# A change to a kernel

A Trainium2 kernel in raw Bass. Each change is traced through the code before it is run; then its result is given, and at the end why.

## The inputs

From the reference program:

~~~python
kernel_name = 'mk_gnn_resnorm_d4_gnn_r32_c984d5'
~~~

The reference program's inputs, by name, type and shape:

~~~text
x: float32 [3125, 32]
src: int32 [100000]
dst: int32 [100000]
edge_type_86: int32 [100000]
L0_gnn_weight: float32 [16, 32, 32]
L0_gnn_w_comp: float32 [86, 16]
L0_gnn_self_loop_weight: float32 [32, 32]
L0_gnn_A1_w: float32 [32, 32]
L0_gnn_A1_b: float32 [32]
L0_gnn_A2_w: float32 [32, 32]
L0_gnn_A2_b: float32 [32]
L0_gnn_rel_emb: float32 [86, 32]
L2_gnn_attn_w: float32 [64]
~~~

## The kernel

This version passes the check below. Parts that the changes do not touch are left out, as marked.

~~~python
from contextlib import ExitStack
from math import sqrt
import concourse.bass as bass
from concourse import mybir
F32, I32 = mybir.dt.float32, mybir.dt.int32
I8, BF16, F16, FP8, U8 = mybir.dt.int8, mybir.dt.bfloat16, mybir.dt.float16, mybir.dt.float8e4, mybir.dt.uint8
ALU, ACT, AX = mybir.AluOpType, mybir.ActivationFunctionType, mybir.AxisListType
P = 128
NODES, FEAT = 3125, 32
BLOCKS = -(-NODES // P)
NODES_PAD = BLOCKS * P
EDGES = 100000
TILES = -(-EDGES // P)
RELS, BASES = 86, 16
ROW = 64
BANK = 512
CHUNKS = [(c, min(BANK, NODES - c)) for c in range(0, NODES, BANK)]
PER_BANK = BANK // ROW
STEPS, ALPHA = 10, 0.1
# ... lines 20 to 24 left out
SLOTS = 4
GROUPS = -(-TILES // SLOTS)
WINDOW = SLOTS * P
GROUPED = GROUPS * WINDOW
PAGE = 20
STARTS = (0, 1, 5, 9)
WIDTH = 11
HOTS = WIDTH + 1
PAIR_DSTS = (8, WIDTH, WIDTH, HOTS)
PAIRS = PAGE * BLOCKS
LINE = 7
LINES = GROUPS // LINE
BATCH = 4
BATCHES = GROUPS // BATCH
AHEAD = 21
SIDES = 14
# ... lines 41 to 49 left out
MIXES = BASES + 1
SCORED = FEAT + 1
REL_COLS = SCORED + BASES
SIDE = RELS + PAGE
PROJ = 2 * FEAT + SCORED
PROJ_AT, PROJ_PER_BANK = 100, 5
assert LINES * LINE == GROUPS == BATCHES * BATCH and PAIRS <= BANK and LINE_ROWS * LINE_GROUPS == GROUPS
ADJ_COLS = BLOCKS * P
ADJ_MAX = 8
PARTS = 2 * FEAT + 1
PART_SCALE = 128.0
SET = 4
SETS = -(-BLOCKS // SET)
SUM_AT = 72
SOFT = FEAT + 1
SOFT_SCALE = 8192.0
SOFT_PER_BANK = 7
# ... lines 67 to 70 left out
DEGREES_BEFORE = (5, 15, 16)
SRC_NORM_MAX, DST_NORM_MAX = 0.945, 100.0
SUM_BANKS = 8 - SET
EARLY = 5 * SET
P_REL, P_SUM, P_MAX, P_SOFT, P_OUTDEG, P_PROP = range(6)
ROWS_GATHERED = {P_REL: 3, P_SUM: 1, P_MAX: 2, P_SOFT: 2, P_OUTDEG: 0, P_PROP: 1}
SUM_COLS = {P_REL: FEAT, P_SUM: FEAT + 1, P_SOFT: FEAT + 1, P_OUTDEG: 1, P_PROP: FEAT}
def rows_of(b):
    return min(P, NODES - b * P)
class Chain:
    def __init__(self, eng, sem):
        self.eng, self.sem, self.count, self.loops = eng, sem, 0, []
    def value(self):
        total = self.count
        for var, per_turn, _, _ in self.loops:
            total = var * per_turn + total
        return total
    def link(self, instruction):
        self.step(instruction)
        self.wait()
# ... lines 91 to 104 left out
    def cut(self, cols, dt=F32, n=P, n0=0):
# ... lines 106 to 111 left out
def gnn(nc, x_pad, edges, src_cols, dst_cols, next_cols, bases, dst_rows_in, rel_rows_in, a1_rows, a2_rows, rel_emb_cols,
         weight, w_comp, w_comp_t, self_loop, a1_t, a2_t, rel_emb, attn_w, out):
    ctx = ExitStack()
    with ctx:
        def sb(name, shape, dt=F32):
            return ctx.enter_context(nc.sbuf_tensor(name, shape, dt))
        def sem(name):
            return ctx.enter_context(nc.semaphore(name))
# ... lines 120 to 129 left out
        work = sb("work", [P, BLOCKS, FEAT])
        stat = sb("stat", [P, 4, BLOCKS])
        src_norm = sb("src_norm", [P, BLOCKS])
# ... lines 133 to 146 left out
        eps = sb("eps", [P, 1])
# ... lines 148 to 156 left out
        adj = adj_words[:, :].bitcast(FP8)[:, 0:BLOCKS * ADJ_COLS].rearrange("p (b n) -> p b n", b=BLOCKS)
# ... lines 158 to 211 left out
        nothing = sweep.cut(BANK, BF16, n=1)
        square_sums = sweep.cut(GROUPS)
        HOT_NO_AT = 7 * BANK + 256
        COUNTS, FETCHED, MIXED, MOVED, SMALL = [bank * BANK for bank in (0, 2, 4, 6, 7)]
        dense = Carver(arena, ARENA)
        parts = dense.cut(2 * BLOCKS * (PARTS + 1), F16).rearrange("p (s b c) -> p s b c", s=2, b=BLOCKS)
        restart = dense.cut(BLOCKS * FEAT).rearrange("p (b f) -> p b f", b=BLOCKS)
        keep, unscale = dense.cut(BLOCKS), dense.cut(BLOCKS)
# ... lines 220 to 223 left out
        by_dst = dense.cut(2 * BLOCKS).rearrange("p (e b) -> p e b", e=2)
        spread_of = dense.cut(4)
        score_row = dense.cut(NODES_PAD)
        scaled = dense.cut(2 * BLOCKS * SOFT).rearrange("p (e b c) -> p e b c", e=2, b=BLOCKS)
        soft_parts = dense.cut(BLOCKS * 4 * SOFT, F16).rearrange("p (b h e c) -> p b h e c", b=BLOCKS, h=2, e=2)
# ... lines 229 to 237 left out
        soft_sums = dense.cut(2 * BLOCKS * SOFT).rearrange("p (e b c) -> p e b c", e=2, b=BLOCKS)
        def soft_at(j):
            return (4 + j // SOFT_PER_BANK) * BANK + j % SOFT_PER_BANK * 2 * SOFT
        def all_at(j):
            return soft_at(j) - 4 * BANK
        ps = ctx.enter_context(nc.psum_tensor("ps", [P, 8 * BANK], F32))
        def ps_block(b, cols, n=P, first_bank=0):
            at = first_bank * BANK + b * ROW
            return ps[0:n, at:at + cols]
        def ps_blocks(cols, b0, b1, n=P):
            return ps[0:n, b0 * ROW:b1 * ROW].rearrange("p (b c) -> p b c", c=ROW)[:, :, 0:cols]
        def proj_at(b):
            return b // PROJ_PER_BANK * BANK + b % PROJ_PER_BANK * PROJ_AT
        def proj_blocks(n, first, last):
            banks = ps[:, n * BANK:n * BANK + PROJ_PER_BANK * PROJ_AT].rearrange("p (b c) -> p b c", c=PROJ_AT)
# ... lines 253 to 258 stand in the diff
        vector_steps = sem("vector_steps")
        src_loaded, edges_loaded = sem("src_loaded"), sem("edges_loaded")
        small_out, small_copied = sem("small_out"), sem("small_copied")
        xT_out, xT_ready = sem("xT_out"), sem("xT_ready")
# ... lines 263 to 283 left out
        flags_counted, flags_summed = sem("flags_counted"), sem("flags_summed")
        dense_steps = sem("dense_steps")
        layer_sums, layer_nodes, layer_copied = sem("layer_sums"), sem("layer_nodes"), sem("layer_copied")
        d_root_in, d_root_out = sem("d_root_in"), sem("d_root_out")
# ... lines 288 to 293 stand in the diff
        soft_parts_ready = sem("soft_parts_ready")
        masks_made, scalar_masks = sem("masks_made"), sem("scalar_masks")
        above_ready, above_used = sem("above_ready"), sem("above_used")
        general_steps = sem("general_steps")
# ... lines 298 to 314 left out
        result_ready, stored = sem("result_ready"), sem("stored")
# ... lines 316 to 320 left out
        nth_sum = {p: n + 1 for n, p in enumerate(summed)}
# ... lines 322 to 333 left out
        def _(sp):
# ... lines 335 to 356 left out
            def run_sweep():
# ... lines 358 to 367 left out
                for g in range(GROUPS):
                    if g % LINE == 0:
# ... lines 370 to 373 left out
                        sp.dma_start(lines[0:RELS, c % 2, :], line_table[0:1, of].to_broadcast([RELS, LINE * WINDOW]))\
                          .then_inc(line_in[c % 2], 16)
                        sp.dma_start(lines[RELS:SIDE, c % 2, :], line_table[1:2, of].to_broadcast([PAGE, LINE * WINDOW]))\
# ... lines 377 to 385 left out
                    store_rows(g)
                sp.wait_ge(rows_paged, 16 * GROUPS)
                sp.dma_start(agg[:, 0:BLOCKS - 1, 0:FEAT], agg_table[0:(BLOCKS - 1) * P, :].rearrange("(b p) f -> p b f", p=P))\
                  .then_inc(agg_loaded, 16)
# ... lines 390 to 398 stand in the diff
                dtable = dst_table.rearrange("(b p) c -> p b c", p=P)
                def load_tiles(base):
                    with sp.Fori(0, TILES) as t:
# ... lines 402 to 412 left out
                with sp.Fori(0, STEPS) as s:
# ... lines 414 to 416 left out
                sp.wait_ge(result_ready, 1)
                sp.dma_start(out.rearrange("(b p) f -> p b f", p=P), x[:]).then_inc(stored, 16)
                sp.wait_ge(stored, 16)
# ... lines 420 to 487 left out
        def _(pe):
            pe.wait_ge(inputs_loaded, 16 * LOADS)
            pe.wait_ge(constants_made, CONSTANTS)
            for b in range(BLOCKS):
                mm = nc.tensor.matmul(ps[0:FEAT, b * P:(b + 1) * P], x[:, b, :], ident[:], start=True, stop=True)
                if b % 4 == 3 or b == BLOCKS - 1:
                    mm.then_inc(xT_out, 1)
# ... lines 495 to 499 left out
            for b in range(BLOCKS):
                if b % 4 == 0:
                    pe.wait_ge(xT_ready, b // 4 + 1)
                mm = nc.tensor.matmul(ps[:, proj_at(b):proj_at(b) + PROJ], xT[:, b * P:(b + 1) * P], a12[:],
                                      start=True, stop=True)
                if b % PROJ_PER_BANK == PROJ_PER_BANK - 1:
                    mm.then_inc(projected, 1)
# ... lines 507 to 509 left out
            def run_sweep():
                pe.wait_ge(sweep_cleared, 1)
                def fetch(g):
# ... lines 513 to 517 left out
                    for k in range(SLOTS):
                        at = FETCHED + g % 2 * BANK + k * REL_COLS
                        e = g % LINE * WINDOW + k * P
                        for j in range(3):
                            mm = nc.tensor.matmul(ps[:, at:at + REL_COLS], lines[:, c % 2, e:e + P], side[:, g % SIDES, j, :],
                                                  start=(j == 0), stop=(j == 2))
                    mm.then_inc(fetched, 1)
                def count(g):
# ... lines 526 to 529 left out
                    for k in range(SLOTS):
                        first, end = STARTS[k], STARTS[k] + min(PAIR_DSTS[k], WIDTH)
                        for d0, d1 in ((first, counted_to), (counted_to, end)):
                            if d1 > d0:
                                mm = nc.tensor.matmul(ps[:, at + d0 * BLOCKS:at + d1 * BLOCKS], row_hot[:, h, k, :],
# ... lines 535 to 537 left out
                    if g + 1 < GROUPS:
# ... lines 539 to 541 left out
                        mm = nc.tensor.matmul(ps[:, to:to + BLOCKS], row_hot[:, h, SLOTS - 1, :],
                                              pair_hot[:, h, SLOTS - 1, WIDTH * BLOCKS:HOTS * BLOCKS], start=True, stop=False)
                    mm.then_inc(pairs_used, 1)
                def sum_mixed(g):
                    pe.wait_ge(mixed_ready, g + 1)
                    at, h, u = MIXED + g % 2 * BANK, g % 2, g % AHEAD
                    for q in range(SLOTS):
                        first = STARTS[q] * MIXES
                        mm = nc.tensor.matmul(ps[q * FEAT:(q + 1) * FEAT, at + first:at + first + WIDTH * MIXES],
                                              xp[:, u, q, 0:FEAT], mixed[:, h, q, 0:WIDTH, :].rearrange("p d m -> p (d m)"),
                                              start=True, stop=True, tile_position=(0, q * FEAT))
                    if g + 1 < GROUPS:
                        if g >= 1:
                            pe.wait_ge(sumsT_copied, g)
                        to, q = MIXED + (g + 1) % 2 * BANK, SLOTS - 1
                        mm = nc.tensor.matmul(ps[q * FEAT:(q + 1) * FEAT, to:to + MIXES], xp[:, u, q, 0:FEAT],
                                              mixed[:, h, q, WIDTH, :], start=True, stop=True, tile_position=(0, q * FEAT))
                    mm.then_inc(mixed_used, 1)
                def times_bases(c):
                    pe.wait_ge(sumsT_copied, (c + 1) * BATCH)
                    pe.wait_ge(moved_copied, c)
                    for m in range(MIXES):
                        mm = nc.tensor.matmul(ps[0:BATCH * PAGE, MOVED:MOVED + FEAT], sumsT[:, c % 2, :, m], mix[:, m, :],
                                              start=(m == 0), stop=(m == MIXES - 1))
                    mm.then_inc(moved_out, 1)
                for bank in range(2):
                    nc.tensor.matmul(ps[:, MIXED + bank * BANK:MIXED + bank * BANK + PAGE * MIXES], nothing[:, 0:P],
# ... lines 569 to 576 left out
                    if g % BATCH == 1 and g > BATCH:
                        times_bases(g // BATCH - 1)
                times_bases(BATCHES - 1)
                pe.wait_ge(flags_counted, 1)
# ... lines 581 to 587 stand in the diff
                            pe.wait_ge(set_read, before + (n - SUM_BANKS + 1))
                        spans = [(0, EARLY), (EARLY, BLOCKS)] if n == 0 else [(0, BLOCKS)]
                        for first, last in spans:
                            for j in blocks:
# ... lines 592 to 598 stand in the diff
                        mm.then_inc(set_summed, 1)
                neighbour_sum(0, 1, PARTS)
                pe.wait_ge(s_dst_ready, 1)
                for b in range(BLOCKS):
                    mm = nc.tensor.matmul(ps[:, b * P:(b + 1) * P], s_dst[:, b:b + 1].to_broadcast([P, P]), ident[:],
                                          start=True, stop=True)
                    if b % 4 == 3 or b == BLOCKS - 1:
                        mm.then_inc(score_row_out, 1)
                def bank_first(j):
                    return j % SOFT_PER_BANK == 0
                def bank_last(j):
# ... lines 610 to 618 stand in the diff
                    all_sums(b)
                pe.wait_ge(score_row_copied, len(CHUNKS))
                pe.wait_ge(soft_parts_ready, 2)
                for b in range(BLOCKS):
                    pe.wait_ge(above_ready, b + 1)
                    for j in range(BLOCKS):
                        for h in range(2):
                            mm = nc.tensor.matmul(ps[:, soft_at(j):soft_at(j) + 2 * SOFT],
                                                  above[:, b % MASKS, j * P:(j + 1) * P],
                                                  soft_parts[:, b, h].rearrange("p e c -> p (e c)"),
                                                  start=(b == 0 and h == 0 and bank_first(j)),
                                                  stop=(b == BLOCKS - 1 and h == 1 and bank_last(j)))
# ... lines 631 to 637 stand in the diff
                    mm = nc.tensor.matmul(ps[0:RELS, c * BANK:(c + 1) * BANK], wc[:], wb[:, c * BANK:(c + 1) * BANK],
                                          start=True, stop=True)
                mm.then_inc(relations_out, 1)
                pe.sem_inc(tile_done, 1)
                def edge_sums(p, tile):
                    cols = SUM_COLS[p]
                    for c, w in CHUNKS:
                        nc.tensor.matmul(ps[0:cols, c:c + w], zeros[:, 0:cols], zeros[:, 0:w], start=True, stop=False)
                    with pe.Fori(0, TILES) as t:
                        pe.wait_ge(tile_ready, t + tile + 1)
                        for c, w in CHUNKS:
                            mm = nc.tensor.matmul(ps[0:cols, c:c + w], val[:, 0:cols], hot[:, c:c + w],
                                                  start=False, stop=False)
                        mm.then_inc(tile_done, 1)
                    for c, w in CHUNKS:
                        mm = nc.tensor.matmul(ps[0:cols, c:c + w], zeros[:, 0:cols], zeros[:, 0:w], start=False, stop=True)
                    mm.then_inc(sums_out, 1)
                def to_nodes(p, nth):
                    pe.wait_ge(sums_copied, nth)
                    cols = SUM_COLS[p]
                    for b in range(BLOCKS):
                        mm = nc.tensor.matmul(ps_block(b, cols, rows_of(b)), aggT[0:cols, b * P:b * P + rows_of(b)],
                                              ident[0:cols, 0:cols], start=True, stop=True)
                    mm.then_inc(nodes_out, 1)
                def top_to_nodes(nth):
                    pe.wait_ge(top_ready, nth)
                    for b in range(BLOCKS):
                        n = rows_of(b)
                        mm = nc.tensor.matmul(ps[0:n, b * P:(b + 1) * P], top_g[:, b * P:b * P + n], ident[:],
                                              start=True, stop=True)
                    mm.then_inc(top_out, 1)
                for p in range(P_PROP):
# ... lines 670 to 673 left out
                    if p == P_REL:
# ... lines 675 to 677 left out
                        for b in range(BLOCKS):
                            mm = nc.tensor.matmul(ps[0:FEAT, b * P:(b + 1) * P], last_row[:, b, 0:FEAT], ident[:],
                                                  start=True, stop=True)
                        mm.then_inc(lastT_out, 1)
                        pe.wait_ge(lastT_ready, 1)
                        for b in range(BLOCKS):
                            mm = nc.tensor.matmul(ps_block(b, FEAT), lastT[:, b * P:(b + 1) * P], sl[:],
                                                  start=True, stop=True)
                        mm.then_inc(current_out, 1)
# ... lines 687 to 694 left out
        def _(act):
# ... lines 696 to 701 left out
            for nth, c in enumerate(range(0, NODES_PAD, BANK)):
                w = min(BANK, NODES_PAD - c)
                act.wait_ge(xT_out, nth + 1)
                a.copy(xT[0:FEAT, c:c + w], ps[0:FEAT, c:c + w]).then_inc(xT_ready, 1)
            for n in range(BLOCKS // PROJ_PER_BANK):
                act.wait_ge(projected, n + 1)
                last = a.copy(q_whole[:, n * PROJ_PER_BANK:(n + 1) * PROJ_PER_BANK, :], proj_blocks(n, 2 * FEAT, PROJ))
            last.then_inc(q_made, 1)
            for n in range(BLOCKS // PROJ_PER_BANK):
                own = slice(n * PROJ_PER_BANK, (n + 1) * PROJ_PER_BANK)
                a.copy(rows[:, own, FEAT:ROW], proj_blocks(n, 0, FEAT))
                last = a.copy(dst_rows[:, own, :], proj_blocks(n, FEAT, 2 * FEAT))
            last.then_inc(rows_made, 1)
            def run_sweep():
                act.wait_ge(sweep_cleared, 1)
                def make_rows(g):
# ... lines 718 to 720 left out
                    for k in range(ROWS_BY_SCALAR):
                        last = a.activation(row_hot[:, h, k, :], row_no[:], ACT.Square, bias=row_f[:, g, k:k + 1], scale=-1.0)
                    last.then_inc(row_distances, 1)
                    act.wait_ge(row_distances, g + 1)
                    hot_rows = row_hot[:, h, 0:ROWS_BY_SCALAR].rearrange("p k v -> p (k v)")
                    a.activation(hot_rows, hot_rows, ACT.Relu, bias=1.0, scale=-1.0).then_inc(row_hot_ready, 1)
# ... lines 727 to 775 left out
            def run_dense():
                def root(nth):
                    act.wait_ge(d_root_in, nth)
                    a.activation(stat[:, 2, :], stat[:, 1, :], ACT.Sqrt, bias=eps[:], scale=1.0 / FEAT)\
                     .then_inc(d_root_out, 1)
# ... lines 781 to 785 left out
                first, second, third = DEGREES_BEFORE
                a.activation(spare[:], eps[:], ACT.Sqrt)
                out_degrees(0, first)
                root(1)
                out_degrees(first, second)
                root(2)
                out_degrees(second, third)
                def copy_score_row(first, last):
                    for c in range(first, last):
# ... lines 795 to 797 left out
                def high_parts(nth, e):
                    act.wait_ge(scaled_ready, nth)
                    a.copy(soft_parts[:, :, 0, e, :], scaled[:, e]).then_inc(high_ready, 1)
                a.activation(spare[:], eps[:], ACT.Exp)
                act.wait_ge(arguments_ready, 1)
                a.activation(by_src[:, 1, :], level, ACT.Exp, scale=SLOPE)
                a.activation(by_src[:, 0, :], level, ACT.Exp).then_inc(factors_ready, 1)
# ... lines 805 to 809 left out
                a.activation(by_dst.rearrange("p e b -> p (e b)"), by_dst.rearrange("p e b -> p (e b)"), ACT.Exp)\
                 .then_inc(factors_ready, 1)
                act.wait_ge(score_row_copied, len(CHUNKS))
                done = third
                for n, b in enumerate(BY_SCALAR):
                    if n >= 2:
                        act.wait_ge(above_ready, BY_SCALAR[n - 2] + 1)
                    a.activation(mask_signs[:, 2 + n % 2, 0:NODES], score_row[:, 0:NODES], ACT.Sign, bias=least[:, b:b + 1],
                                 scale=-1.0).then_inc(scalar_masks, 1)
                    if n >= 1:
                        out_degrees(done, done + 1)
                        done += 1
                out_degrees(done, BLOCKS)
# ... lines 823 to 830 stand in the diff
                    nc.scalar.activation(score_g[:, 1:2], score_g[:, 0:1], ACT.Tanh, scale=1.0 / sqrt(FEAT))\
                       .then_inc(weight_out, 1)
                for n in (1, 2):
                    act.wait_ge(root_in, n)
                    nc.scalar.activation(stat[:, 2, :], stat[:, 1, :], ACT.Sqrt, bias=eps[:], scale=1.0 / FEAT)\
# ... lines 836 to 840 left out
                nc.scalar.activation(stat[:, 2, :], stat[:, 1, :], ACT.Sqrt, bias=eps[:], scale=1.0 / FEAT)\
                   .then_inc(root_out, 1)
                act.wait_ge(root_in, 4)
                nc.scalar.activation(src_norm[:], src_norm[:], ACT.Sqrt).then_inc(root_out, 1)
                nc.scalar.activation(dst_norm[:], dst_norm[:], ACT.Sqrt).then_inc(root_out, 1)
                act.wait_ge(root_in, 5)
                nc.scalar.activation(stat[:, 2, :], stat[:, 1, :], ACT.Sqrt, bias=eps[:], scale=1.0 / FEAT)\
# ... lines 848 to 850 left out
        def _(dve):
# ... lines 852 to 854 left out
            def spread(per_node, cols):
                return per_node.unsqueeze(2).to_broadcast([P, BLOCKS, cols])
            def norm_start(link):
                link(v.tensor_reduce(stat[:, 0, :], x[:], AX.X, ALU.add))
                link(v.tensor_scalar(stat[:, 0, :], stat[:, 0, :], -1.0 / FEAT, None, ALU.mult))
                link(v.tensor_tensor(x[:], x[:], spread(stat[:, 0, :], FEAT), ALU.add))
                link(v.tensor_tensor(work[:], x[:], x[:], ALU.mult))
                link(v.tensor_reduce(stat[:, 1, :], work[:], AX.X, ALU.add))
            def norm_end(link):
                link(v.reciprocal(stat[:, 3, :], stat[:, 2, :]))
                link(v.tensor_tensor(x[:], x[:], spread(stat[:, 3, :], FEAT), ALU.mult))
            def split(link, whole, rest, to):
                link(v.tensor_copy(to[0], whole))
                link(v.tensor_tensor(rest, whole, to[0], ALU.subtract))
# ... lines 869 to 946 left out
            def run_sweep():
# ... lines 948 to 956 left out
                def make_line(g):
# ... lines 958 to 960 left out
                    own = lines[:, c % 2, g % LINE * WINDOW:(g % LINE + 1) * WINDOW]
                    v.tensor_scalar(own, own, side_no[0:SIDE, 1:2], None, ALU.is_equal).then_inc(lines_ready, 1)
# ... lines 963 to 968 left out
                def make_pairs(g):
# ... lines 970 to 972 left out
                    for k in range(SLOTS):
# ... lines 974 to 976 left out
                        last = v.tensor_scalar(pair_hot[:, h, k, 0:n], pair_no[:, 0:n], pair_of[:, g, k:k + 1], None,
                                               ALU.is_equal)
                    last.then_inc(pairs_ready, 1)
# ... lines 980 to 982 left out
                def score_edges(g):
# ... lines 984 to 988 left out
                    v.tensor_reduce(score[:, g % 2, :], product, AX.X, ALU.add).then_inc(score_ready, 1)
                def make_mixed(g):
# ... lines 991 to 994 left out
                    v.tensor_tensor(mixed[:, g % 2, :, :, BASES], next_no_ps.unsqueeze(1).to_broadcast(n),
                                    last_off_1[:, g, :].unsqueeze(2).to_broadcast(n), ALU.is_equal)
                    dve.wait_ge(weight_ready, g + 1)
                    link(v.scalar_tensor_tensor(out=weighted, in0=weight_e[:, g % 2, :].unsqueeze(2)
                                                .to_broadcast([P, SLOTS, HOTS]), scalar=0.0, in1=own_hot,
                                                op0=ALU.max, op1=ALU.mult))
                    n = [P, SLOTS, HOTS, BASES]
                    v.tensor_tensor(mixed[:, g % 2, :, :, 0:BASES],
                                    fetched_of(g)[:, :, SCORED:REL_COLS].unsqueeze(2).to_broadcast(n),
                                    weighted.unsqueeze(3).to_broadcast(n), ALU.mult).then_inc(mixed_ready, 1)
# ... lines 1005 to 1018 left out
                link(v.tensor_reduce(flag_parts[:, 1:2], square_sums, AX.X, ALU.max))
# ... lines 1020 to 1024 left out
            def run_dense():
                chain = Chain(dve, dense_steps)
                link = chain.link
                def layer_norm(nth):
                    norm_start(link)
# ... lines 1030 to 1037 stand in the diff
                    blocks = ps[:, sum_at(n, 0):sum_at(n, 0) + SET * to_next].rearrange("p (k c) -> p k c", c=to_next)
# ... lines 1039 to 1044 stand in the diff
                link(v.memset(all_but_lowest, ALL_BUT_LOWEST))
                link(v.memset(above_words[:, :, -(-NODES // 4):NODE_WORDS], 0))
                link(v.tensor_scalar(work[:], agg[:, :, 0:FEAT], 0.0, None, ALU.max))
                link(v.tensor_tensor(x[:], x[:], work[:], ALU.add))
                layer_norm(1)
                for n in range(SETS):
                    b0, b1 = set_blocks(n)
                    link(v.tensor_scalar(parts[:, 1, b0:b1, HIGH], x[:, b0:b1, :], PART_SCALE, None, ALU.mult))
                    link(v.scalar_tensor_tensor(out=parts[:, 1, b0:b1, LOW], in0=x[:, b0:b1, :], scalar=PART_SCALE,
                                                in1=parts[:, 1, b0:b1, HIGH], op0=ALU.mult, op1=ALU.subtract))
                    dve.sem_inc(parts_ready, 1)
                for n in range(SETS):
                    b0, b1 = set_blocks(n)
                    dve.wait_ge(set_summed, n + 1)
                    link(v.tensor_reduce(work[:, b0:b1, :], both_parts(n), AX.X, ALU.add))
                    link(v.tensor_scalar(dst_norm[:, b0:b1].unsqueeze(2), summed(n, COUNT), 1.0, None, ALU.max))
                    dve.sem_inc(set_read, 1)
                    link(v.scalar_tensor_tensor(out=x[:, b0:b1, :], in0=work[:, b0:b1, :], scalar=1.0 / PART_SCALE,
                                                in1=x[:, b0:b1, :], op0=ALU.mult, op1=ALU.add))
                layer_norm(2)
                def own_scores(half, to):
                    w = attn[:, half * FEAT:(half + 1) * FEAT].unsqueeze(1).to_broadcast([P, BLOCKS, FEAT])
                    link(v.tensor_tensor(work[:], x[:], w, ALU.mult))
                    link(v.tensor_reduce(to, work[:], AX.X, ALU.add))
# ... lines 1069 to 1071 left out
                link(v.tensor_reduce(spread_of[:, 0:1], s_src, AX.X, ALU.max))
# ... lines 1073 to 1075 left out
                link(v.tensor_scalar(level, s_src, spread_of[:, 1:2], None, ALU.subtract))
                link(v.tensor_scalar(by_dst[:, 0, :], s_dst, spread_of[:, 1:2], None, ALU.add))
                link(v.scalar_tensor_tensor(out=top, in0=by_dst[:, 0, :], scalar=SLOPE, in1=by_dst[:, 0, :],
                                            op0=ALU.mult, op1=ALU.max))
                link(v.scalar_tensor_tensor(out=by_dst[:, 1, :], in0=by_dst[:, 0, :], scalar=SLOPE, in1=top,
                                            op0=ALU.mult, op1=ALU.subtract))
                link(v.tensor_tensor(by_dst[:, 0, :], by_dst[:, 0, :], top, ALU.subtract))
                dve.sem_inc(arguments_ready, 1)
                dve.wait_ge(factors_ready, 1)
# ... lines 1085 to 1089 left out
                for nth, e in ((1, 1), (2, 0)):
                    dve.wait_ge(high_ready, nth)
                    link(v.tensor_tensor(soft_parts[:, :, 1, e, :], scaled[:, e], soft_parts[:, :, 0, e, :], ALU.subtract))
# ... lines 1093 to 1122 left out
                link(v.tensor_scalar(src_norm[:], src_count, 1.0, None, ALU.max))
                dve.sem_inc(d_root_in, 1)
                dve.wait_ge(d_root_out, 3)
                link(v.tensor_scalar(unscale, src_norm[:], 1.0 / PART_SCALE, None, ALU.mult))
                link(v.reciprocal(stat[:, 0, :], src_norm[:]))
                link(v.tensor_scalar(src_norm[:], stat[:, 0, :], PART_SCALE, None, ALU.mult))
# ... lines 1129 to 1153 stand in the diff
                    link(v.tensor_copy(parts[:, half, b0:b1, HIGH], work[:, b0:b1, :]))
# ... lines 1155 to 1179 stand in the diff
                def layer_norm(_, roots):
                    norm_start(link)
                    dve.sem_inc(root_in, 1)
                    dve.wait_ge(root_out, roots)
                    norm_end(link)
                def sums_to_nodes(p, nth):
                    cols = SUM_COLS[p]
                    dve.wait_ge(sums_out, nth)
                    for c, w in CHUNKS:
                        link(v.tensor_copy(aggT[0:cols, c:c + w], ps[0:cols, c:c + w]))
                    dve.sem_inc(sums_copied, 1)
                    dve.wait_ge(nodes_out, nth)
                    for b in range(0, BLOCKS, PER_BANK):
                        e = min(b + PER_BANK, BLOCKS - 1)
                        if e > b:
                            link(v.tensor_copy(agg[:, b:e, 0:cols], ps_blocks(cols, b, e)))
                    n = rows_of(BLOCKS - 1)
                    link(v.tensor_copy(agg[0:n, BLOCKS - 1:BLOCKS, 0:cols], ps_blocks(cols, BLOCKS - 1, BLOCKS, n)))
                def top_to_nodes(nth):
                    dve.sem_inc(top_ready, 1)
                    dve.wait_ge(top_out, nth)
                    for b in range(BLOCKS):
                        n = rows_of(b)
                        link(v.tensor_reduce(stat[0:n, 3, b:b + 1], ps[0:n, b * P:(b + 1) * P], AX.X, ALU.max))
# ... lines 1204 to 1210 left out
                link(v.memset(stat[:], 0.0))
# ... lines 1212 to 1215 left out
                for c in range(0, FEAT * FEAT, BANK):
# ... lines 1217 to 1354 left out
                dve.sem_inc(result_ready, 1)
# ... lines 1356 to 1376 left out
    after = np.full((GROUPED,), NOWHERE, np.int32)
# ... lines 1378 to 1406 left out
~~~

## The check

Each version is built for the chip and then run in the instruction-level simulator with its race detector on. The run must end, and the outputs must be finite and agree with the reference within bounds. A version can fail by a data race, a semaphore race, a deadlock, NaN or inf, wrong values, a read of memory that it has not written, or a refusal by the build. The simulator fills memory that was never written with NaN and refuses most reads of bytes that still belong to an earlier tile.

## Change 1, to the kernel above

~~~diff
--- before.py
+++ after.py
@@ -253,6 +253,14 @@
             return banks[:, :, first:last]
         def sum_at(n, k):
             return k * BANK if n == 0 else (SET + (n - 1) % SUM_BANKS) * BANK + k * SUM_AT
+        def first_at(j):
+            n = j // SET
+            half = 1 if n == SETS - 1 else n % 2
+            return n // 2 * BANK + half * (BANK // 2) + j % SET * ROW
+        def set_blocks(n):
+            return n * SET, min((n + 1) * SET, BLOCKS)
+        soft_chunks = [(b, min(b + SOFT_PER_BANK, BLOCKS)) for b in range(0, BLOCKS, SOFT_PER_BANK)]
+        normed = soft_chunks + [set_blocks(n) for n in range(SETS)]
         inputs_loaded = sem("inputs_loaded")
         constants_made = sem("constants_made")
         cleared = sem("cleared")
@@ -288,6 +296,7 @@
         parts_ready, set_summed, set_read = sem("parts_ready"), sem("set_summed"), sem("set_read")
         degree_out = sem("degree_out")
         range_in, range_out = sem("range_in"), sem("range_out")
+        all_summed, tail_root_in, tail_root_out = sem("all_summed"), sem("tail_root_in"), sem("tail_root_out")
         s_dst_ready, score_row_out, score_row_copied = sem("s_dst_ready"), sem("score_row_out"), sem("score_row_copied")
         arguments_ready, factors_ready = sem("arguments_ready"), sem("factors_ready")
         scaled_ready, high_ready = sem("scaled_ready"), sem("high_ready")
@@ -390,9 +399,11 @@
                 last = rows_of(BLOCKS - 1)
                 sp.dma_start(agg[0:last, BLOCKS - 1, 0:FEAT], agg_table[(BLOCKS - 1) * P:NODES, :]).then_inc(agg_loaded, 16)
             def run_dense():
-                sp.wait_ge(result_ready, 1)
-                sp.dma_start(out.rearrange("(b p) f -> p b f", p=P), x[:]).then_inc(stored, 16)
-                sp.wait_ge(stored, 16)
+                by_block = out.rearrange("(b p) f -> p b f", p=P)
+                for nth, (b0, b1) in enumerate(((0, EARLY), (EARLY, BLOCKS))):
+                    sp.wait_ge(result_ready, nth + 1)
+                    sp.dma_start(by_block[:, b0:b1, :], x[:, b0:b1, :]).then_inc(stored, 16)
+                sp.wait_ge(stored, 32)
             def run_general():
                 sp.dma_start(rel_rows[:, 0:FEAT], rel_emb).then_inc(embedding_in, 16)
                 table = feat_table.rearrange("(b p) c -> p b c", p=P)
@@ -581,7 +592,25 @@
                 nc.tensor.matmul(ps[:, SMALL:SMALL + 1], ones[:], flag_parts[:, 0:1], start=True, stop=True)\
                   .then_inc(flags_summed, 1)
             def run_dense():
+                def first_propagation():
+                    for nth, (first, last) in enumerate(soft_chunks[0:2]):
+                        pe.wait_ge(parts_ready, SETS + nth + 1)
+                        for j in range(BLOCKS):
+                            for b in range(first, last):
+                                nc.tensor.matmul(ps[:, first_at(j):first_at(j) + 2 * FEAT], adj[:, b, j * P:(j + 1) * P],
+                                                 parts[:, 0, b, 0:2 * FEAT], start=(b == 0 and j % (2 * SET) == 0),
+                                                 stop=False)
+                    pe.wait_ge(parts_ready, SETS + len(soft_chunks))
+                    for n in range(SETS):
+                        for j in range(*set_blocks(n)):
+                            for b in range(soft_chunks[2][0], BLOCKS):
+                                mm = nc.tensor.matmul(ps[:, first_at(j):first_at(j) + 2 * FEAT],
+                                                      adj[:, b, j * P:(j + 1) * P], parts[:, 0, b, 0:2 * FEAT],
+                                                      start=False,
+                                                      stop=(b == BLOCKS - 1 and (j % (2 * SET) == 2 * SET - 1 or j == b)))
+                        mm.then_inc(set_summed, 1)
                 def neighbour_sum(before, half, cols):
+                    parts_before = before if before == 0 else before - SETS + len(soft_chunks)
                     for n in range(SETS):
                         blocks = range(n * SET, min((n + 1) * SET, BLOCKS))
                         if n > SUM_BANKS:
@@ -592,7 +621,7 @@
                                 at = sum_at(n, j % SET)
                                 for b in range(first, last):
                                     if n == 0 and j == 0 and b % SET == 0:
-                                        pe.wait_ge(parts_ready, before + (b // SET + 1))
+                                        pe.wait_ge(parts_ready, parts_before + (b // SET + 1))
                                     mm = nc.tensor.matmul(ps[:, at:at + cols], adj[:, b, j * P:(j + 1) * P],
                                                           parts[:, half, b, 0:cols],
                                                           start=(b == 0), stop=(b == BLOCKS - 1))
@@ -610,9 +639,11 @@
                     return j % SOFT_PER_BANK == SOFT_PER_BANK - 1 or j == BLOCKS - 1
                 def all_sums(b):
                     for j in range(BLOCKS):
-                        nc.tensor.matmul(ps[:, all_at(j):all_at(j) + 2 * SOFT], adj[:, b, j * P:(j + 1) * P],
-                                         soft_parts[:, b, :, 1, :], start=(b == 0 and bank_first(j)),
-                                         stop=(b == BLOCKS - 1 and bank_last(j)))
+                        mm = nc.tensor.matmul(ps[:, all_at(j):all_at(j) + 2 * SOFT], adj[:, b, j * P:(j + 1) * P],
+                                              soft_parts[:, b, :, 1, :], start=(b == 0 and bank_first(j)),
+                                              stop=(b == BLOCKS - 1 and bank_last(j)))
+                    if b == BLOCKS - 1:
+                        mm.then_inc(all_summed, 1)
                 pe.wait_ge(score_row_copied, 4)
                 pe.wait_ge(soft_parts_ready, 1)
                 for b in range(ALL_LEAD):
@@ -631,7 +662,8 @@
                     mm.then_inc(above_used, 1)
                     if b + ALL_LEAD < BLOCKS:
                         all_sums(b + ALL_LEAD)
-                for s in range(STEPS):
+                first_propagation()
+                for s in range(1, STEPS):
                     neighbour_sum((s + 1) * SETS, s % 2, 2 * FEAT)
             def run_general():
                 for c in range(FEAT * FEAT // BANK):
@@ -823,8 +855,10 @@
                 act.wait_ge(d_root_in, 3)
                 a.activation(src_norm[:], src_norm[:], ACT.Sqrt)
                 a.activation(dst_norm[:], dst_norm[:], ACT.Sqrt).then_inc(d_root_out, 1)
-                root(4)
-                root(5)
+                for n, (b0, b1) in enumerate(normed):
+                    act.wait_ge(tail_root_in, n + 1)
+                    a.activation(stat[:, 2, b0:b1], stat[:, 1, b0:b1], ACT.Sqrt, bias=eps[:], scale=1.0 / FEAT)\
+                     .then_inc(tail_root_out, 1)
             def run_general():
                 with act.Fori(0, TILES) as t:
                     act.wait_ge(score_out, t + 1)
@@ -1030,8 +1064,22 @@
                     dve.sem_inc(d_root_in, 1)
                     dve.wait_ge(d_root_out, nth)
                     norm_end(link)
-                def set_blocks(n):
-                    return n * SET, min((n + 1) * SET, BLOCKS)
+                def over(per_node, b0, b1, cols=FEAT):
+                    return per_node[:, b0:b1].unsqueeze(2).to_broadcast([P, b1 - b0, cols])
+                def center(n):
+                    b0, b1 = normed[n]
+                    own = x[:, b0:b1, :]
+                    link(v.tensor_reduce(stat[:, 0, b0:b1], own, AX.X, ALU.add))
+                    link(v.scalar_tensor_tensor(out=own, in0=over(stat[:, 0, :], b0, b1), scalar=-1.0 / FEAT, in1=own,
+                                                op0=ALU.mult, op1=ALU.add))
+                    link(v.tensor_tensor(work[:, b0:b1, :], own, own, ALU.mult))
+                    link(v.tensor_reduce(stat[:, 1, b0:b1], work[:, b0:b1, :], AX.X, ALU.add))
+                    dve.sem_inc(tail_root_in, 1)
+                def scale_rows(n):
+                    b0, b1 = normed[n]
+                    dve.wait_ge(tail_root_out, n + 1)
+                    link(v.reciprocal(stat[:, 3, b0:b1], stat[:, 2, b0:b1]))
+                    link(v.tensor_tensor(x[:, b0:b1, :], x[:, b0:b1, :], over(stat[:, 3, :], b0, b1), ALU.mult))
                 def summed(n, cols):
                     b0, b1 = set_blocks(n)
                     to_next = BANK if n == 0 else SUM_AT
@@ -1039,6 +1087,9 @@
                     return blocks[:, 0:b1 - b0, cols]
                 def both_parts(n):
                     return summed(n, slice(0, 2 * FEAT)).rearrange("p k (h f) -> p k f h", h=2)
+                def first_parts(n):
+                    b0, b1 = set_blocks(n)
+                    return ps[:, first_at(b0):first_at(b0) + (b1 - b0) * ROW].rearrange("p (k h f) -> p k f h", h=2, f=FEAT)
                 HIGH, LOW, COUNT = slice(0, FEAT), slice(FEAT, 2 * FEAT), slice(2 * FEAT, PARTS)
                 dve.wait_ge(agg_loaded, 32)
                 link(v.memset(parts[:, 1, :, COUNT], 1.0))
@@ -1129,25 +1180,39 @@
                 link(v.reciprocal(keep, dst_norm[:]))
                 link(v.scalar_tensor_tensor(out=keep, in0=keep, scalar=1.0 - ALPHA, in1=stat[:, 0, :],
                                             op0=ALU.mult, op1=ALU.mult))
+                positive, total = soft_sums[:, 0], soft_sums[:, 1]
+                dve.wait_ge(all_summed, 1)
+                for b0, b1 in soft_chunks:
+                    every = ps[:, all_at(b0):all_at(b0) + (b1 - b0) * 2 * SOFT].rearrange("p (b h c) -> p b c h", h=2, c=SOFT)
+                    link(v.tensor_reduce(total[:, b0:b1, :], every, AX.X, ALU.add))
+                dve.wait_ge(factors_ready, 2)
                 dve.wait_ge(above_used, BLOCKS)
-                dve.wait_ge(factors_ready, 2)
-                positive, total = soft_sums[:, 0], soft_sums[:, 1]
-                for b0 in range(0, BLOCKS, SOFT_PER_BANK):
-                    b1 = min(b0 + SOFT_PER_BANK, BLOCKS)
+                def soft_start(c):
+                    b0, b1 = soft_chunks[c]
                     sums = ps[:, soft_at(b0):soft_at(b0) + (b1 - b0) * 2 * SOFT].rearrange("p (b e c) -> p b e c", e=2, c=SOFT)
-                    every = ps[:, all_at(b0):all_at(b0) + (b1 - b0) * 2 * SOFT].rearrange("p (b h c) -> p b c h", h=2, c=SOFT)
-                    v.tensor_tensor(positive[:, b0:b1, :], sums[:, :, 0, :],
-                                    by_dst[:, 0, b0:b1].unsqueeze(2).to_broadcast([P, b1 - b0, SOFT]), ALU.mult)
-                    link(v.tensor_reduce(total[:, b0:b1, :], every, AX.X, ALU.add))
-                    link(v.tensor_tensor(total[:, b0:b1, :], total[:, b0:b1, :], sums[:, :, 1, :], ALU.subtract))
-                link(v.tensor_tensor(total, total, by_dst[:, 1, :].unsqueeze(2).to_broadcast([P, BLOCKS, SOFT]), ALU.mult))
-                link(v.tensor_tensor(total, total, positive, ALU.add))
-                link(v.tensor_scalar(stat[:, 0, :], total[:, :, FEAT], 1e-30, None, ALU.max))
-                link(v.reciprocal(stat[:, 1, :], stat[:, 0, :]))
-                link(v.tensor_tensor(work[:], total[:, :, 0:FEAT], spread(stat[:, 1, :], FEAT), ALU.mult))
-                link(v.tensor_tensor(x[:], x[:], work[:], ALU.add))
-                layer_norm(4)
-                link(v.tensor_tensor(work[:], x[:], spread(src_norm[:], FEAT), ALU.mult))
+                    own, new = total[:, b0:b1, :], work[:, b0:b1, :]
+                    v.tensor_tensor(positive[:, b0:b1, :], sums[:, :, 0, :], over(by_dst[:, 0, :], b0, b1, SOFT), ALU.mult)
+                    link(v.tensor_tensor(own, own, sums[:, :, 1, :], ALU.subtract))
+                    link(v.tensor_tensor(own, own, over(by_dst[:, 1, :], b0, b1, SOFT), ALU.mult))
+                    link(v.tensor_tensor(own, own, positive[:, b0:b1, :], ALU.add))
+                    link(v.tensor_scalar(stat[:, 0, b0:b1], own[:, :, FEAT], 1e-30, None, ALU.max))
+                    link(v.reciprocal(stat[:, 2, b0:b1], stat[:, 0, b0:b1]))
+                    link(v.tensor_tensor(new, own[:, :, 0:FEAT], over(stat[:, 2, :], b0, b1), ALU.mult))
+                    link(v.tensor_tensor(x[:, b0:b1, :], x[:, b0:b1, :], new, ALU.add))
+                    center(c)
+                def soft_end(c):
+                    b0, b1 = soft_chunks[c]
+                    scale_rows(c)
+                    new = work[:, b0:b1, :]
+                    link(v.tensor_tensor(new, x[:, b0:b1, :], over(src_norm[:], b0, b1), ALU.mult))
+                    link(v.tensor_copy(parts[:, 0, b0:b1, HIGH], new))
+                    link(v.tensor_tensor(parts[:, 0, b0:b1, LOW], new, parts[:, 0, b0:b1, HIGH], ALU.subtract))
+                    dve.sem_inc(parts_ready, 1)
+                for c in range(len(soft_chunks)):
+                    soft_start(c)
+                    if c >= 1:
+                        soft_end(c - 1)
+                soft_end(len(soft_chunks) - 1)
                 link(v.tensor_scalar(restart, work[:], ALPHA, None, ALU.mult))
                 def split_set(n, half):
                     b0, b1 = set_blocks(n)
@@ -1155,25 +1220,32 @@
                     link(v.tensor_tensor(parts[:, half, b0:b1, LOW], work[:, b0:b1, :], parts[:, half, b0:b1, HIGH],
                                          ALU.subtract))
                     dve.sem_inc(parts_ready, 1)
-                for n in range(SETS):
-                    split_set(n, 0)
-                def propagate(before, half):
+                def end_set(n):
+                    nth = len(soft_chunks) + n
+                    scale_rows(nth)
+                    if normed[nth][1] in (EARLY, BLOCKS):
+                        dve.sem_inc(result_ready, 1)
+                def propagate(s):
                     for n in range(SETS):
                         b0, b1 = set_blocks(n)
                         new = work[:, b0:b1, :]
-                        dve.wait_ge(set_summed, before + (n + 1))
-                        link(v.tensor_reduce(new, both_parts(n), AX.X, ALU.add))
+                        dve.wait_ge(set_summed, (s + 1) * SETS + n + 1)
+                        link(v.tensor_reduce(new, first_parts(n) if s == 0 else both_parts(n), AX.X, ALU.add))
                         dve.sem_inc(set_read, 1)
-                        link(v.tensor_tensor(new, new, keep[:, b0:b1].unsqueeze(2).to_broadcast([P, b1 - b0, FEAT]),
-                                             ALU.mult))
+                        link(v.tensor_tensor(new, new, over(keep, b0, b1), ALU.mult))
                         link(v.tensor_tensor(new, new, restart[:, b0:b1, :], ALU.add))
-                        split_set(n, 1 - half)
+                        if s + 1 < STEPS:
+                            split_set(n, 1 - s % 2)
+                        else:
+                            link(v.tensor_tensor(new, new, over(unscale, b0, b1), ALU.mult))
+                            link(v.tensor_tensor(x[:, b0:b1, :], x[:, b0:b1, :], new, ALU.add))
+                            center(len(soft_chunks) + n)
+                            if n >= 1:
+                                end_set(n - 1)
+                    if s + 1 == STEPS:
+                        end_set(SETS - 1)
                 for s in range(STEPS):
-                    propagate((s + 1) * SETS, s % 2)
-                link(v.tensor_tensor(work[:], work[:], spread(unscale, FEAT), ALU.mult))
-                link(v.tensor_tensor(x[:], x[:], work[:], ALU.add))
-                layer_norm(5)
-                dve.sem_inc(result_ready, 1)
+                    propagate(s)
             def run_general():
                 chain = Chain(dve, general_steps)
                 link = chain.link
~~~

### Trace

1. The hunks, in order.
- H1: adds `first_at` (PSUM banks 0 to 3); `set_blocks` moves up; adds `soft_chunks`, `normed`.
- H2: semaphores `all_summed`, `tail_root_in`, `tail_root_out`.
- H3: store split at EARLY; `result_ready` 1, 2; `stored` 32.
- H4: `first_propagation` on PE; `parts_before`.
- H5: `parts_ready` wait uses `parts_before`.
- H6: `all_summed` incremented by the last `all_sums` matmul.
- H7: PE loop starts at s = 1.
- H8: `root(4)`, `root(5)` become 11 sliced Sqrt on `stat`.
- H9: `over`, `center`, `scale_rows`.
- H10: `first_parts`.
- H11: early reduce of `every`, `soft_start`, `soft_end`, `parts[:, 0]`.
- H12: `end_set`, `propagate(s)`.

2. Numbers. BLOCKS = 25, SETS = 7, SUM_BANKS = 4, EARLY = 20. `soft_chunks` = (0,7), (7,14), (14,21), (21,25). `normed` has 11 entries.

3. `first_at`. j = 0..3 gives 0..192, j = 4..7 gives 256..448: bank 0. j = 8..15 is bank 1, j = 16..23 is bank 2. j = 24 has n = 6, half = 1: 3·512 + 256 = 1792, bank 3. Each output is 64 columns, disjoint, within one bank. `first_parts(n)` reads 256 columns (64 for n = 6), with h = 2 and f = 32, matching HIGH and LOW.

4. Written bits. `start=(b == 0 and j % (2 * SET) == 0)` holds for j = 0, 8, 16, 24: the first matmul in each bank. The Trainium skill, "PSUM — Partial Sum Buffer", states that such a matmul clears the bits of the whole bank, and that later groups on disjoint columns without the flag overwrite first and then add. So j = 1 at b = 0 overwrites and b = 1..24 add. The stop flag falls on j = 7, 15, 23 and on j = 24 through `j == b`: the last write per bank. Each j receives b = 0..6, 7..13, 14..24, all 25 blocks.

5. `parts_ready` counts. The first phase gives 7. `soft_end` gives 8..11. `first_propagation` waits on 8, 9, then 11, covering blocks 0..6, 7..13, 14..24. `propagate(0)` gives 12..18. For s = 1, before = 14, `parts_before` = 14 − 7 + 4 = 11, waits 12..18. For s = 9, before = 70, `parts_before` = 67, waits 68..74; `propagate(8)` ends at 11 + 9·7 = 74. The counts agree.

6. Are banks 0 to 3 free when `first_propagation` starts? They hold the `all_at` sums. The four `every` reduces are linked and come before `soft_start(0)`, and count 8 comes later still, in `soft_end(0)`. `all_summed` rides on the last matmul; "TensorE: Matmul & The Clock Gate" in the Trainium skill states that matmuls end in program order. If mask matmuls still run meanwhile, they write `soft_at`, banks 4 to 7, different banks. `soft_start(2)` and `(3)` read banks 6 and 7 while PE writes banks 0 to 3. Closed.

7. PE against DVE inside `first_propagation`. The last loop runs `for n in range(SETS)` and ends each set with `mm.then_inc(set_summed, 1)`; there is no wait inside it. Set 0 finishes, `set_summed` reaches 8. `propagate(0)`, n = 0, waits `(s + 1) * SETS + n + 1` = 8 and reduces `first_parts(0)`, columns 0..255 of bank 0. PE goes straight on to set 1, 44 matmuls into columns 256..511 of bank 0, all 128 partitions. Does anything keep them apart? PE's last wait was `parts_ready` ≥ 11, before set 0; there is no `set_read` wait. DVE does not wait for 9 before the read. The bytes are disjoint, but the PSUM page cited in step 4 states that two engines on one bank and quadrant collide even on disjoint columns. DVE has only the `restart` multiply between count 11 and this read, while PE has 44 matmuls for set 0, so DVE is likely already waiting and the overlap is real in time. The same pairing recurs for sets 2/3 in bank 1 and 4/5 in bank 2. The earlier layout `sum_at` gave each set banks of its own: sets 1..6 go to banks 4, 5, 6, 7, 4, 5, with the `set_read` wait at `n > SUM_BANKS`. This is a PSUM bank conflict with no ordering.

8. `neighbour_sum` for s = 1 after `first_propagation`. Set 0 writes columns 0..63 of bank k for j = k. j = 0, b = 0 waits on 12, after the read of set 0, but set 1 in bank 0 is read only before count 13: a second unordered same-bank pair, on disjoint bytes. Its start flag clears bits only, and set 1 is complete. In the span (0, 20), j = 0 passes the wait on 16 at b = 16, so sets 0..4 are read before j = 1 starts. j = 2 writes bank 2 columns 0..63, set 4's bytes, already read, while set 5 in columns 256..511 may still be read. j = 3 writes bank 3 columns 0..63 while set 6 at 256..319 may be read; `half = 1` avoids the bytes, not the bank. Banks 4 to 7: `set_read` counts 7 per step still, and the `soft_at` reads precede count 11.

9. `parts` halves. `propagate(0)` writes half 1, last read by the first `neighbour_sum`. `propagate(1)` writes half 0 after `set_summed` ≥ 15, which follows all of `first_propagation` in matmul order. Closed.

10. `stat` between DVE and ScalarE. `soft_start(c)` writes `stat[:, 2, chunk c]` before `center(c)` increments `tail_root_in`; the Sqrt for c writes the same slice after that wait. The Sqrt for c − 1 touches other columns. `scale_rows(n)` waits on n + 1. For the final sets, the earlier reads of rows 1 and 2 are ordered by those same counts. `stat[:, 0]` feeds `keep` in a linked instruction before the overwrite. `tail_root_in` totals 4 + 7 = 11.

11. `work`, `positive`. `soft_end(c)` leaves x·`src_norm` in each chunk after `center(c)`, so `restart` reads the intended values. The unlinked write of `positive` is followed by two linked instructions before its read.

12. Store. `normed[nth][1]` is 20 for set 4 and 25 for set 6: `result_ready` 1 and 2. After the first increment DVE touches x only in blocks 20..24. Both DMAs share `stored`, and only the full 32 is awaited. The branch that selects `run_dense` is left out.

13. Weighing. Counts, values and waits close; no deadlock or unwritten read appears. The fault found is the sharing of banks by two sets: DVE reads set 0 in bank 0 while PE writes set 1 there, with further cases in step 8. The bytes never overlap, so the detector reports nothing for this pair if it compares addresses only; the Trainium skill does not say how it compares. The layout looks deliberate about bytes, but the check names bank conflicts as races, and the printed lines give no ordering. The forecast is a data race in bank 0 at `propagate(0)`, n = 0.

Verdict before the run: it fails with a data race (chance of passing: 42 in 100).

### Result

The version failed with a data race.

~~~text
PsumBankConflict: PSUM bank conflict (core 0): DVE READ(ps) and the earlier PE WRITE(ps) both use PSUM bank 0, partitions 0-31, and nothing orders them: the earlier instruction is PE instruction #8916 and engine DVE is only synchronized with PE instructions through #8901.
Prior Instruction I-19897 :  PE Matmult out=[dt.float32@ps_set+320:[[4096, 128], [1, 64]]] in=[dt.float16@arena_set+1122:[[43300, 128], [1, 64]], dt.float8e4@adj_words_set+55040:[[80000, 128], [1, 128]]] start_tensor_calc=False stop_tensor_calc=False tile_size=(128, 128) tile_position=(0, 0) 
Current Instruction I-36570 : DVE TensorReduce wait:S[set_summed]>=8 out=[dt.float32@work_set:[[800, 128], [1, 128]]] in=[dt.float32@ps_set:[[4096, 128], [64, 4], [1, 32], [32, 2]]] op=AluOpType.add axis=AxisListType.X  update:S[dense_steps]++1
~~~

## Trying a fix

Step 7 found this: the reduce waiting `set_summed` >= 8 reads set 0 in bank 0, while PE #8916, past #8901, writes column 320, block 5 of set 1. A repair must finish both sets before either read, and hold step 8's bank reuse until `set_read` covers each bank.

~~~diff
--- before.py
+++ after.py
@@ -619,4 +619,6 @@
                         for first, last in spans:
                             for j in blocks:
+                                if n == 0 and before == 2 * SETS and first == 0:
+                                    pe.wait_ge(set_read, SETS + min(2 * (j + 1), SETS))
                                 at = sum_at(n, j % SET)
                                 for b in range(first, last):
@@ -1230,5 +1232,6 @@
                         b0, b1 = set_blocks(n)
                         new = work[:, b0:b1, :]
-                        dve.wait_ge(set_summed, (s + 1) * SETS + n + 1)
+                        ready = min(n | 1, SETS - 1) if s == 0 else n
+                        dve.wait_ge(set_summed, (s + 1) * SETS + ready + 1)
                         link(v.tensor_reduce(new, first_parts(n) if s == 0 else both_parts(n), AX.X, ALU.add))
                         dve.sem_inc(set_read, 1)
~~~

At s = 0 DVE now waits for 9, 9, 11, 11, 13, 13, 14, so PE has left the bank being read. At s = 1 PE waits for `set_read` 9, 11, 13, 14 before banks 0 to 3. `propagate(0)` needs only `first_propagation`, which is already issued, so no cycle forms. No total changes. The remaining risk is a later fault in the new sliced tail, or in omitted lines, that this stop hid; the recounted waits make passing likely. Chance of passing: 88 in 100.

The patched version passed the check.

The run confirms that both waits together pass, though not on a chip; neither was tested alone. The patch cures the fault, giving up the overlap of an even set's reduce with its partner's matmuls. The wait for `set_read` 11 adds no order, since step 8's wait on 16 covers sets 0 to 4. The sentence before the patch, "must finish both sets before either read", is too strong: separate banks would also do.

## Why change 1 failed

The rule comes from the Trainium skill, "PSUM — Partial Sum Buffer": two engines that access one bank and quadrant at the same time collide even on disjoint columns. Before the change `sum_at` kept set 0 alone in banks 0 to 3, and within a step a later set re-entered a bank only behind a `set_read` wait.

A chip would be harmed where the accesses overlap in time: that page reports status 1004 and mostly wrong reads (not run).

The trace in hindsight. Step 7 decided it. One clause of step 13 is false: it says that "the check names bank conflicts as races", but the check as printed lists a data race and a semaphore race and does not mention banks. The doubt in step 13, whether the detector "compares addresses only", is settled for this pair: it compares the PSUM accesses of two engines by bank and quadrant. Steps 3, 4, 5 and 8 hold.

The further pairs in step 8 were not reported, as the run stopped earlier. The patched version orders them: each pair of sets is complete before DVE reads it, and at s = 1 PE enters banks 0, 2 and 3 only after the `set_read` counts 9, 13 and 14. Bank 1 is already covered by the wait on 16.

Step 12 rested on a left-out branch and said so.

To carry over. When a change packs several accumulation results into one PSUM bank and signals them one by one, check whether another engine reads a finished result while TensorE still writes its neighbour in the same bank and quadrant. Disjoint columns do not separate them; a bank each or a wait does.
